# Two-layer graph network with segment-softmax aggregation over edge groups

A Trainium2 kernel in raw Bass, and a series of changes to it. Each change is traced through the code, then its result is given.

The kernel runs two message-passing layers over edges taken in groups of 512, each split into four blocks of 128. In layer 0 `lift0` copies gathered rows into `row_psum`, `add0` adds them to the edge rows, `turn0` and `maxima0` find running segment maxima, and `unturn0` with `weigh0` makes the softmax weights. `products0` then multiplies, `sums0` adds weights and products per destination with one-hot matmuls at data-dependent column offsets, and `merge0` folds the 512-column window into `acc`. Every engine runs its own software-pipelined list of stages through `sweep`, with hand-ordered tails in places. Counting semaphores such as `added`, `unturned`, `weighed`, `summed` and `merged` order the engines and protect the PSUM banks.

## The inputs

The reference program's inputs, by name, type and shape:

~~~text
x: float32 [6250, 128]
src: int32 [106250]
dst: int32 [106250]
edge_attr_128: float32 [106250, 128]
L0_gnn_phm_rule: float32 [4, 4, 4]
L0_gnn_W: float32 [4, 32, 32]
L0_gnn_bias: float32 [128]
L0_gnn_beta: float32 []
L1_gnn_W: float32 [128, 128]
L1_gnn_a: float32 [64]
~~~

## The kernel

This version passes the check below. Parts that the changes do not touch are left out, as marked.

~~~python
import concourse.bass as bass
from concourse import mybir
from contextlib import ExitStack
F32 = mybir.dt.float32
BF16 = mybir.dt.bfloat16
I32 = mybir.dt.int32
ALU = mybir.AluOpType
ACT = mybir.ActivationFunctionType
P = 128
def sweep(eng, count, unroll, stages, reach=2, until=None):
    def static_step(s):
        for lag, stage in stages:
            if 0 <= s - lag < count:
                stage(s - lag, (s - lag) % unroll, (s - lag) // unroll)
    turns = (count - 1) // unroll
    first = -(-(max(lag for lag, _ in stages) + reach) // unroll)
    for s in range(first * unroll):
        static_step(s)
    with eng.Fori(first, turns) as i:
        for u in range(unroll):
            for lag, stage in stages:
                stage(i * unroll + (u - lag), (u - lag) % unroll, i if u >= lag else i - 1)
    for s in range(turns * unroll, until or count + max(lag for lag, _ in stages)):
        static_step(s)
def straight(count, stages):
    for s in range(count + max(lag for lag, _ in stages)):
        for lag, stage in stages:
            if 0 <= s - lag < count:
                stage(s - lag)
def apart(eng):
    eng.nop(nofuse=True)
def later(item, n):
    return not isinstance(item, int) or item >= n
def gnn_kernel(nc, x_in, src_in, dst_in, ea_in, rule_in, w0_in, bias_in, beta_in, w1_in, a_in, out):
    N, D = x_in.shape
    E = src_in.shape[0]
    PH = rule_in.shape[0]
    DB = D // PH
    HD = a_in.shape[0] // 2
    H = D // HD
    GB = 4
    GE = GB * P
    RING = 8
    NG = -(-E // (GE * RING)) * RING
    NB = NG * GB
    CT = -(-NB // P)
    FULL = E // P
    NT = -(-N // P)
    LAST = N - (NT - 1) * P
    NBAT = -(-NT // GB)
    TW = D + 2 * H
    IN_BANK = 3
    BIG = 2.0 ** 126
    NOWHERE = -100000
    EPS = 1e-5
    WIN = GE
    HALF = RING // 2
    OFF = 512
    WXB = 4
    DVE_SLOTS = (1, 3)
    WGT = 4
    HRING = 4
    assert NT % GB == 1 and (NBAT - 1) % WXB == 0 and WGT == WXB and NG % RING == 0
    ctx = ExitStack()
    with ctx:
        def sb(name, shape, dt=F32):
            return ctx.enter_context(nc.sbuf_tensor(name, shape, dt))
        def sem(name):
            return ctx.enter_context(nc.semaphore(name))
        def sems(name, n):
            return [sem(f"{name}{i}") for i in range(n)]
        h_dram = nc.dram_tensor("h_dram", [N, D], F32, kind="Internal").ap()
        wx_dram = nc.dram_tensor("wx_dram", [N + WIN, TW], F32, kind="Internal").ap()
        flag_dram = nc.dram_tensor("flag_dram", [NB * P + P], BF16, kind="Internal").ap()
        blk_dram = nc.dram_tensor("blk_dram", [2, CT * P], I32, kind="Internal").ap()
# ... lines 76 to 119 left out
        FIN = 4
# ... lines 121 to 123 left out
        def over(buffer):
            flat = buffer[:, :, :] if len(buffer.shape) == 3 else buffer[:, :, :, :].rearrange("p a b c -> p a (b c)")
            return flat.rearrange("p a b -> p (a b)")[:, 0:CT * P].rearrange("p (t e) -> p t e", e=P)
        acc = sb("acc", [P, 2, N + WIN])
        msg = sb("msg", [P, RING, GB, TW])
        meta_g = sb("meta_g", [P, RING, 2 * GB], I32)
        flags = sb("flags", [P, 2, HALF * GE + 1], BF16)
        window = sb("window", [P, RING, GB, H])
        seg_max = sb("seg_max", [P, 2, GE])
        diff = sb("diff", [P, 2, GE])
        drop = sb("drop", [P, RING])
        scale = sb("scale", [P, RING])
        carried = sb("carried", [P, 2])
        wgt = sb("wgt", [P, WGT, GB, D])
        prod = sb("prod", [P, 2, GB, D])
        onehot = sb("onehot", [P, RING, GB, P])
        onehotT = sb("onehotT", [P, 2, GE])
        log_rows = msg[:, :, :, :].rearrange("p r b t -> p (r b t)")
        res = onehot[:, 0:FIN, :, :].rearrange("p s b d -> p s (b d)")
        above = wgt[:, :, :, :].rearrange("p s b d -> p s (b d)")
        logit_v = sb("logit_v", [P, GB * H])
        logit = sb("logit", [P, WGT, GB * H])
        logit_d = sb("logit_d", [P, 2, GB * H])
        dst_i, prev_i, src_i = (over(b).bitcast(I32) for b in (pos, elu_e, fin))
        dst_f, src_f, start_f = (over(b) for b in (aggT, hT, seg_max))
        sums = ctx.enter_context(nc.psum_tensor("sums", [P, 2, 2, WIN], F32))
        shift_psum = sums[:, 1, 0, :]
        wgt_psum = sums[:, 1, 1, :]
        head_wgt = sums[:, 1, 0, 0:GB * H]
        head_run = sums[0:H, 1, 1, :]
        banks = ctx.enter_context(nc.psum_tensor("banks", [P, 4, GE], F32))
        bank = [banks[:, i, :] for i in range(4)]
        row_psum = bank[2]
        own_sums = sums[:, 0, :, :]
        spare_sums0, spare_sums = banks[:, 2:4, :], banks[:, 0:2, :]
        iota_psum = bank[3][:, 0:P]
        LDX = 5
        const_ready = sem("const_ready")
        self_pool = sem("self_pool")
        pads_in = sem("pads_in")
        edges_in = sem("edges_in")
        weights_in = sem("weights_in")
        x_loaded = sems("x_loaded", LDX)
        node_pad = sem("node_pad")
        setup_dve = sem("setup_dve")
        base_found = sem("base_found")
        key_rows = sem("key_rows")
        dst_rows = sem("dst_rows")
        src_rows = sem("src_rows")
        table_T = sem("table_T")
        table_out = sem("table_out")
        flags_made = sem("flags_made")
        blk_made = sem("blk_made")
# ... lines 177 to 244 left out
        NE_DMA = 9
        W_DMA = 3 + 2 * PH + H
        self_res = sem("self_res")
        packed_ready = sem("packed_ready")
        def sweep_edges(eng, stages, until=None):
            sweep(eng, NG, RING, stages, reach=RING, until=until)
        def extent(b):
            return (1, LAST) if b == NBAT - 1 else (GB, P)
        def last(stage, back, **where):
            g = NG - 1 - back
            stage(g, g % RING, g // RING, **where)
        block = ctx.enter_context(nc.Block())
        def offsets(eng, g):
            word = eng.value_load(packed[0:1, bass.ds(g, 1)], min_val=0, max_val=(WIN - P) * (1 + OFF + OFF * OFF))
            parts = (word % OFF, word // OFF % OFF, word // (OFF * OFF))
            return [0] + [nc.s_assert_within(eng.snap(x), 0, WIN - P, skip_runtime_bounds_check_because=
                                             "9 bits each, made by a min with WIN - P") for x in parts]
        @block.sync
        def _(sp):
            def rows(flat, lo, n):
                return flat[lo:lo + n * P].rearrange("(c e) -> c e", e=P)
# ... lines 266 to 314 left out
            def store_h(b, u, use):
                sp.wait_ge(ln0_h[u], use + 1)
                if isinstance(b, int) and b == NBAT - 1:
                    sp.dma_start(h_dram[b * GE:N, :], wgt[0:LAST, u, 0, :]).then_inc(h_stored[u], 16)
                else:
                    sp.dma_start(h_dram[bass.ds(b * GE, GE), :].rearrange("(t p) d -> p t d", p=P),
                                 wgt[:, u, :, :]).then_inc(h_stored[u], 16)
            sweep(sp, NBAT, WXB, [(0, store_h)])
            def load_lists(g, s, use, k):
                half = slice(s, s + HALF)
                if later(g, RING):
                    sp.wait_ge(k["onehots"], g - (RING - HALF))
                    apart(sp)
                    if k is L0:
# ... lines 329 to 336 left out
            def load_flags(g, s, k, rows):
                if later(g, RING):
                    sp.wait_ge(k["dropped"], g - (RING - HALF))
                    apart(sp)
                run = flag_dram[bass.ds(g * GE, HALF * GE + 1)].rearrange("(a e) -> a e", a=1)
                sp.dma_start(flags[0:rows, s // HALF, :], run.to_broadcast([rows, HALF * GE + 1])
                             ).then_inc(k["flagged"][s // HALF], 16)
            def load0(g, s, use):
# ... lines 345 to 348 left out
                if isinstance(g, int) and (g + 1) * GE > E:
# ... lines 350 to 355 left out
                    if rest > 0:
                        sp.dma_start(msg[0:rest, s, whole, 0:D], ea_in[E - rest:E, :]).then_inc(L0["loaded"][s], 16)
                else:
                    sp.dma_start(msg[:, s, :, 0:D],
# ... lines 360 to 362 left out
            def flags0(g, s, use):
                if s % HALF == 0:
                    load_flags(g, s, L0, P)
            sp.wait_ge(pads_stored, 16)
            sweep_edges(sp, [(0, load0), (1, flags0)])
            sp.wait_ge(L0["onehots"], NG)
            for q in range(HRING):
                sp.wait_ge(L0["gathered"][q], 64 * (NG // HRING))
            load_lists(0, 0, 0, L1)
            def store_wx(b, u, use):
                sp.wait_ge(mid_wx, b + 1)
                if isinstance(b, int) and b == NBAT - 1:
                    sp.dma_start(wx_dram[b * GE:N, :], msg[0:LAST, u, 0, :]).then_inc(wx_stored[u], 16)
                else:
                    sp.dma_start(wx_dram[bass.ds(b * GE, GE), :].rearrange("(t p) d -> p t d", p=P),
                                 msg[:, u, :, :]).then_inc(wx_stored[u], 16)
            sweep(sp, NBAT, WXB, [(0, store_wx)])
            sp.wait_ge(packed_ready, 1)
# ... lines 381 to 392 left out
            def flags1(g, s, use):
                if s % HALF == 0:
                    load_flags(g, s, L1, H)
            sweep_edges(sp, [(0, load1), (2, flags1)])
            def store_out(b):
                t, r = extent(b)
                sp.wait_ge(fin_out, b + 1)
                if t == 1:
                    sp.dma_start(out[b * GE:N, :], res[0:r, b % FIN, 0:D]).then_inc(out_stored[b % FIN], 16)
                else:
                    sp.dma_start(out[b * GE:(b + 1) * GE, :].rearrange("(t p) d -> p t d", p=P),
                                 res[:, b % FIN, :].rearrange("p (t d) -> p t d", d=D)).then_inc(out_stored[b % FIN], 16)
# ... lines 405 to 407 left out
        def loads0(g):
            if (g + 1) * GE <= E:
                return 1
            left = max(E - g * GE, 0)
            return (left >= P) + (left % P > 0)
        @block.gpsimd
        def _(pool):
# ... lines 415 to 443 left out
            pool.memset(spare[:, :], 1.0).then_inc(self_pool, 1)
            pool.memset(zero_row[:, :], 0.0).then_inc(self_pool, 1)
            pool.memset(msg[:, :, :, :], 0.0).then_inc(self_pool, 1)
            pool.wait_ge(self_pool, 17)
            pool.memset(junk[:, :], 0.0).then_inc(const_ready, 1)
            def batch_numbers(b, u, done):
                n = 1 if isinstance(b, int) and b == NBAT - 1 else GB
                apart(pool)
                pool.tensor_copy(norm_b[:, u, :, 0:n], norm[:, :, bass.ds(b * GB, n)]).then_inc(done, 1)
            def numbers0(b, u, use):
                if later(b, WXB):
                    pool.wait_ge(ln0_h[u], use)
                batch_numbers(b, u, ln0_numbers)
            def residual(b, u, use):
                if u not in DVE_SLOTS:
                    pool.wait_ge(ln0_h[u], use + 1)
                    apart(pool)
                    last = isinstance(b, int) and b == NBAT - 1
                    t = GB if not last else 1
                    tiles = nodes[:, bass.ds(b * GB, t), :] if not last else nodes[:, b * GB:b * GB + 1, :]
                    pool.tensor_tensor(tiles, tiles, wgt[:, u, 0:t, :], ALU.add).then_inc(ln0_sum[u], 1)
            pool.wait_ge(normed, 1)
            sweep(pool, NBAT, WXB, [(0, numbers0), (2, residual)])
            for u in range(WXB):
                pool.wait_ge(h_stored[u], 16 * ((NBAT - 1 - u) // WXB + 1))
            def gather0(g, s, use):
                pool.wait_ge(L0["listed"][s // HALF], 16 * (use + 1))
                if later(g, HRING):
                    pool.wait_ge(L0["lifted"], g - (HRING - 1))
                apart(pool)
                for b in range(GB):
                    pool.indirect_dma_start(hg[:, s % HRING, b, :], None, h_dram,
                                            bass.IndirectOffsetOnAxis(ap=meta_g[:, s, b:b + 1], axis=0)
                                            ).then_inc(L0["gathered"][s % HRING], 16)
# ... lines 478 to 482 left out
            def add_bias(b):
                t = 1 if b == NBAT - 1 else GB
                tiles = nodes[:, b * GB:b * GB + t, :]
                pool.tensor_tensor(tiles, tiles, bias_all[:, :].rearrange("p (a d) -> p a d", a=1).to_broadcast([P, t, D]),
                                   ALU.add).then_inc(bias_added, 1)
            straight(NBAT, [(0, add_bias)])
            def near0(b):
                w = LAST if b == NBAT - 1 else GE
                seed = ring_h[:, b % HRING, 0:w]
                pool.wait_ge(mid_seed, b + 1)
                if b >= 2:
                    pool.wait_ge(mid_lifted, b - 1)
                pool.tensor_tensor(diff[:, b % 2, 0:w], acc[:, 1, b * GE:b * GE + w], seed, ALU.mult).then_inc(mid_near, 1)
                pool.wait_ge(mid_near, b + 1)
                pool.tensor_tensor(seed, acc[:, 0, b * GE:b * GE + w], seed, ALU.mult).then_inc(mid_quot, 1)
# ... lines 498 to 510 left out
            def residual_sum(b):
                if b % 2:
                    pool.wait_ge(fin_above, b // 2 + 1)
                    tiles = above[:, b % FIN, :].rearrange("p (t d) -> p t d", d=D)
                    pool.tensor_tensor(tiles, tiles, nodes[:, b * GB:(b + 1) * GB, :], ALU.add).then_inc(fin_sum, 1)
            straight(NBAT, [(0, residual_sum)])
        @block.scalar
        def _(act):
# ... lines 519 to 539 left out
            def logs(b):
                if b < RING:
                    return onehot[:, b, :, :].rearrange("p b n -> p (b n)")
                return log_rows[:, (b - RING) * GE:(b - RING + 1) * GE]
            def merge(g, s, use, k, read_out, where=own_sums):
                if not (isinstance(g, int) and g == 0):
                    node = act.value_load(blk_row[0:1, 1, bass.ds(g * GB, 1)], min_val=0, max_val=N - 1)
                act.wait_ge(k["summed"], g + 1)
                if isinstance(g, int) and g == 0:
                    if read_out is not None:
                        act.wait_ge(read_out, NBAT)
                    act.activation(acc[:, :, 0:WIN], where, ACT.Copy).then_inc(k["merged"], 1)
                    return
                act.wait_ge(k["factored"], g + 1)
                act.wait_ge(k["merged"], g)
                apart(act)
                act.activation(carried[:, :], acc[:, :, bass.ds(node, 1)].rearrange("p k a -> p (k a)"), ACT.Copy,
                               scale=scale[:, s:s + 1]).then_inc(k["acts"], 1)
                act.wait_ge(k["acts"], g)
                apart(act)
                act.activation(acc[:, 0, bass.ds(node, 1)], where[:, 0, 0:1], ACT.Identity,
                               bias=carried[:, 0:1])
                act.activation(acc[:, 1, bass.ds(node, 1)], where[:, 1, 0:1], ACT.Identity,
                               bias=carried[:, 1:2])
                act.activation(acc[:, :, bass.ds(node + 1, WIN - 1)], where[:, :, 1:WIN], ACT.Copy
                               ).then_inc(k["merged"], 1)
            act.wait_ge(weights_in, 16 * W_DMA)
            act.wait_ge(blk_loaded, 16)
            for u in range(WXB):
                if u not in DVE_SLOTS:
                    act.wait_ge(ln0_sum[u], (NBAT - 1 - u) // WXB + 1)
            def weigh0(g, s, use):
                act.wait_ge(L0["unturned"], g + 1)
                if later(g, WGT):
                    act.wait_ge(L0["summed"], g - (WGT - 1))
                act.activation(wgt[:, s % WGT, :, :], shift_psum.rearrange("p (b d) -> p b d", b=GB), ACT.Exp)
                if later(g, 1):
                    act.wait_ge(L0["multiplied"], g)
                act.activation(wgt_psum, shift_psum, ACT.Exp).then_inc(L0["weighed"], 1)
                act.wait_ge(L0["dropped"], g + 1)
                act.activation(scale[:, s:s + 1], drop[:, s:s + 1], ACT.Exp).then_inc(L0["factored"], 1)
            def merge0(g, s, use, where=own_sums):
                merge(g, s, use, L0, None, where)
            def lift0(g, s, use):
                turn = 2 * use + (s >= HRING)
                act.wait_ge(L0["gathered"][s % HRING], 64 * (turn + 1))
                if later(g, 1):
                    act.wait_ge(L0["added"], g)
                act.activation(row_psum, ring_h[:, s % HRING, :], ACT.Copy).then_inc(L0["lifted"], 1)
            sweep_edges(act, [(5, merge0), (0, lift0), (3, weigh0)], until=NG - 1)
            last(weigh0, 3)
            last(merge0, 5)
            last(weigh0, 2)
            last(lift0, 0)
            last(merge0, 4)
            last(weigh0, 1)
            last(merge0, 3, where=spare_sums0)
            last(weigh0, 0)
            last(merge0, 2)
            last(merge0, 1, where=spare_sums0)
            act.activation(spare[:, :], spare[:, :], ACT.Ln)
            last(merge0, 0)
            act.wait_ge(L0["merged"], NG)
            def log0(b):
                w = LAST if b == NBAT - 1 else GE
                act.activation(logs(b)[:, 0:w], acc[:, 1, b * GE:b * GE + w], ACT.Ln).then_inc(mid_log, 1)
            def seed0(b):
                w = LAST if b == NBAT - 1 else GE
                act.wait_ge(mid_log, b + 1)
                if b >= HRING:
                    act.wait_ge(mid_out, b - HRING + 1)
                act.activation(ring_h[:, b % HRING, 0:w], logs(b)[:, 0:w], ACT.Exp, scale=-1.0).then_inc(mid_seed, 1)
            def lift_near0(b):
                w = LAST if b == NBAT - 1 else GE
                act.wait_ge(mid_near, b + 1)
                if b >= HRING:
                    act.wait_ge(mid_agg, b - HRING + 1)
                act.activation(bank[b % HRING][:, 0:w], diff[:, b % 2, 0:w], ACT.Copy).then_inc(mid_lifted, 1)
# ... lines 618 to 632 left out
            def h1(b):
                if b >= 2:
                    act.wait_ge(mid_hT_psum, b - 1)
                for t in range(1 if b == NBAT - 1 else GB):
                    n = b * GB + t
                    ins = act.activation(hn[:, b % 2, t, :], nodes[:, n, :], ACT.Relu,
                                         bias=norm[:, 1, n:n + 1], scale=norm[:, 0, n:n + 1])
                ins.then_inc(mid_h, 1)
            straight(NBAT, [(0, h1)])
            def weigh1(g, s, use):
                act.wait_ge(L1["shifted"], g + 1)
                if later(g, 1):
                    act.wait_ge(L1["multiplied"], g)
                act.activation(head_wgt, logit_d[:, s % 2, :], ACT.Exp).then_inc(L1["headed"], 1)
                if later(g, WGT):
                    act.wait_ge(L1["summed"], g - (WGT - 1))
                act.activation(wgt[:, s % WGT, :, :].rearrange("p b (h d) -> p (b h) d", h=H),
                               logit_d[:, s % 2, :].rearrange("p (k a) -> p k a", a=1).to_broadcast([P, GB * H, HD]),
                               ACT.Exp).then_inc(L1["weighed"], 1)
                act.activation(scale[:, s:s + 1], bank[3][:, 64 + s:65 + s], ACT.Exp).then_inc(L1["factored"], 1)
            def spread1(g, s, use):
                act.wait_ge(L1["onehotsT"], g + 1)
                if later(g, 2):
                    act.wait_ge(L1["targets"], g - 1)
                act.activation(onehotT[:, s % 2, :], bank[0][:, :], ACT.Copy).then_inc(L1["spread"], 1)
            def merge1(g, s, use, where=own_sums):
                merge(g, s, use, L1, mid_agg, where)
            sweep_edges(act, [(5, weigh1), (1, spread1), (7, merge1)], until=NG + 2)
# ... lines 661 to 668 left out
            def elu(b):
# ... lines 670 to 678 left out
                act.wait_ge(fin_neg, b + 1)
                act.activation(below, below, ACT.Exp, scale=-1.0).then_inc(fin_exp, 1)
            straight(NBAT, [(0, elu)])
        @block.vector
        def _(dve):
            dve.memset(nodes[:, NT - 1, :], 0.0).then_inc(node_pad, 1)
            links = [0]
            def link(ins):
                links[0] += 1
                ins.then_inc(setup_dve, 1)
                dve.wait_ge(setup_dve, links[0])
            def statistics(b):
                apart(dve)
                for t in range(1 if isinstance(b, int) and b == NBAT - 1 else GB):
                    ins = dve.bn_stats(stats[:, bass.ds(b * GB + t, 1), :].rearrange("p a k -> p (a k)"),
                                       nodes[:, bass.ds(b * GB + t, 1), :].rearrange("p a d -> p (a d)"))
                ins.then_inc(measured, 1)
# ... lines 696 to 727 left out
            link(dve.tensor_tensor(start_f[:, :, :], dst_i[:, :, :], prev_i[:, :, :], ALU.not_equal))
            dve.tensor_scalar(flag_b[:, :, :], start_f[:, :, :], -BIG, None, ALU.mult).then_inc(flags_made, 1)
            dve.tensor_tensor(dst_f[:, :, :], dst_f[:, :, :], blk_f[:, :, 2:3].to_broadcast([P, CT, P]), ALU.subtract
                              ).then_inc(key_rows, 1)
# ... lines 732 to 739 left out
            def h0(b, u, use):
                if u in DVE_SLOTS:
# ... lines 742 to 754 left out
                    lnx = diff[:, 0, :].rearrange("p (t d) -> p t d", d=D)
                    dve.tensor_scalar(wgt[:, u, :, :], lnx, 0.0, None, ALU.max).then_inc(ln0_h[u], 1)
                    tiles = nodes[:, bass.ds(b * GB, GB), :]
                    dve.scalar_tensor_tensor(tiles, lnx, 0.0, tiles, ALU.max, ALU.add).then_inc(ln0_part, 2)
# ... lines 759 to 773 left out
            dve.tensor_scalar(neg_ident[:, :], ident[:, :], -1.0, None, ALU.mult)
            dve.tensor_scalar(beta_ident[:, :], ident[:, :], beta[:, 0:1], None, ALU.mult).then_inc(beta_ready, 1)
            for j in range(2):
                ins = dve.tensor_scalar(a_heads[:, j * H:(j + 1) * H], head_mask[:, :], a_col[:, j:j + 1], None, ALU.mult)
# ... lines 778 to 781 left out
            def one_hot(g, s, use, k):
                if later(g, RING):
                    dve.wait_ge(k["summed"], g - (RING - 1))
                dve.wait_ge(k["listed"][s // HALF], 16 * (use + 1))
                key = meta_g[:, s, GB:2 * GB].bitcast(F32)
                for b in range(GB):
                    ins = dve.tensor_scalar(onehot[:, s, b, :], iota_f[:, :], key[:, b:b + 1], None, ALU.is_equal)
                ins.then_inc(k["onehots"], 1)
            def segment_max(g, s, use, k, n, data):
                par = s % 2
# ... lines 792 to 804 left out
                if k is L0 and later(g, 2):
                    dve.wait_ge(L0["unturned"], g - 1)
                dve.tensor_tensor_scan(seg_max[0:n, par, ::-1], flag[:, GE:0:-1], run[:, ::-1], -BIG,
                                       ALU.add, ALU.max).then_inc(k["scanned"], 1)
                dve.wait_ge(k["scanned"], 2 * g + 2)
                if not (isinstance(g, int) and g == 0):
                    if later(g, RING):
                        dve.wait_ge(k["factored"], g - (RING - 1))
                    dve.scalar_tensor_tensor(drop[0:n, s:s + 1], run_end, seg_max[0:n, par, 0:1],
                                             flag[:, 0:1], ALU.subtract, ALU.add).then_inc(k["dropped"], 1)
                else:
                    dve.memset(drop[0:n, s:s + 1], 0.0).then_inc(k["dropped"], 1)
            def add0(g, s, use):
                base = sum(loads0(q) for q in range(s, min(g, NG) if isinstance(g, int) else 0, RING))
                want = 16 * (base + loads0(g)) if isinstance(g, int) else 16 * (use + 1)
                dve.wait_ge(L0["loaded"][s], want)
                apart(dve)
                dve.wait_ge(L0["lifted"], g + 1)
                dve.tensor_tensor(msg[:, s, :, 0:D], msg[:, s, :, 0:D],
                                  row_psum.rearrange("p (b d) -> p b d", b=GB), ALU.add
                                  ).then_inc(L0["added"], 1)
            def maxima0(g, s, use):
                dve.wait_ge(L0["msgT"], g + 1)
                segment_max(g, s, use, L0, P, bank[s % 2][:, :])
            def products0(g, s, use):
                if later(g, 2):
                    dve.wait_ge(L0["summed"], g - 1)
                dve.wait_ge(L0["weighed"], g + 1)
                dve.tensor_tensor(prod[:, s % 2, :, :], wgt_psum.rearrange("p (b d) -> p b d", b=GB), msg[:, s, :, 0:D],
                                  ALU.mult).then_inc(L0["multiplied"], 1)
            def one_hot0(g, s, use):
                if later(g, RING):
                    dve.wait_ge(L0["summed"], g - (RING - 1))
                dve.wait_ge(L0["listed"][s // HALF], 16 * (use + 1))
                key = meta_g[:, s, GB:2 * GB].bitcast(F32).rearrange("p (b a) -> p b a", a=1).to_broadcast([P, GB, P])
                steps = iota_psum.rearrange("p (a n) -> p a n", a=1).to_broadcast([P, GB, P])
                dve.tensor_tensor(onehot[:, s, :, :], steps, key, ALU.is_equal).then_inc(L0["onehots"], 1)
            dve.wait_ge(table_out, 2 * CT)
            link(dve.tensor_copy(iota_psum, iota_f[:, :]))
            sweep_edges(dve, [(0, add0), (0, one_hot0), (3, products0), (1, maxima0)], until=NG - 1)
            last(products0, 3)
            last(maxima0, 1)
            last(one_hot0, 0)
            last(add0, 0)
            last(products0, 2)
            last(maxima0, 0)
            last(products0, 1)
            last(products0, 0)
            dve.tensor_scalar(phm_neg[:, :], phm[:, :, :].rearrange("p j b -> p (j b)"), -1.0, None, ALU.mult
                              ).then_inc(phm_turned, 1)
            def quotient0(b):
                w = LAST if b == NBAT - 1 else GE
                dve.wait_ge(mid_quot, b + 1)
                dve.wait_ge(mid_lifted, b + 1)
                rows = ring_h[:, b % HRING, 0:w]
                dve.scalar_tensor_tensor(rows, bank[b % HRING][:, 0:w], 2.0, rows, ALU.subtract, ALU.mult).then_inc(mid_agg, 1)
            def finish0(b):
                last = b == NBAT - 1
                t = 1 if last else GB
                rows = LAST if last else P
                dve.wait_ge(mid_out, b + 1)
                dve.wait_ge(bias_added, b + 1)
                tiles = nodes[0:rows, b * GB:b * GB + t, :]
                dve.tensor_tensor(tiles, tiles, sums[0:rows, b % 2, 0, 0:t * D].rearrange("p (t d) -> p t d", d=D), ALU.add
                                  ).then_inc(self_res, 1)
                dve.wait_ge(self_res, b + 1)
# ... lines 871 to 874 left out
            def hT1(b, u, use):
                dve.wait_ge(mid_hT_psum, b + 1)
                if later(b, 2):
                    dve.wait_ge(mid_wx_psum, b - 1)
                w = P if isinstance(b, int) and b == NBAT - 1 else GE
                dve.tensor_copy(hT[:, u % 2, 0:w], bank[u % 2][:, 0:w]).then_inc(mid_hT, 1)
            def wx1(b, u, use):
                dve.wait_ge(mid_wx_psum, b + 1)
                if later(b, WXB):
                    dve.wait_ge(wx_stored[u], 16 * use)
                if not (isinstance(b, int) and b == NBAT - 1):
                    dve.tensor_copy(msg[:, u, IN_BANK, :], sums[:, u % 2, 1, 0:TW])
                t = 1 if isinstance(b, int) and b == NBAT - 1 else IN_BANK
                dve.tensor_copy(msg[:, u, 0:t, :], bank[2 + u % 2][:, 0:t * TW].rearrange("p (t d) -> p t d", d=TW)
                                ).then_inc(mid_wx, 1)
            sweep(dve, NBAT, WXB, [(1, hT1), (3, wx1)])
            def one_hot1(g, s, use):
                one_hot(g, s, use, L1)
            def logits1(g, s, use):
# ... lines 894 to 897 left out
                dve.tensor_tensor(logit_v[:, :].rearrange("p (b h) -> p b h", h=H),
                                  bank[1][:, 0:GB * H].rearrange("p (b h) -> p b h", h=H),
                                  msg[:, s, :, D:D + H], ALU.add).then_inc(L1["logits"], 1)
                dve.wait_ge(L1["logits"], 2 * g + 1)
                dve.scalar_tensor_tensor(logit[:, s % WGT, :], logit_v[:, :], 0.2, logit_v[:, :], ALU.mult, ALU.max
                                         ).then_inc(L1["logits"], 1)
            def maxima1(g, s, use):
                dve.wait_ge(L1["msgT"], g + 1)
                segment_max(g, s, use, L1, H, bank[2][0:H, :])
            def shift1(g, s, use):
                dve.wait_ge(L1["unturned"], g + 1)
                if later(g, 2):
                    dve.wait_ge(L1["weighed"], g - 1)
                dve.tensor_tensor(logit_d[:, s % 2, :], logit[:, s % WGT, :], bank[3][:, 0:GB * H], ALU.subtract
                                  ).then_inc(L1["shifted"], 1)
            def products1(g, s, use):
                if later(g, 2):
                    dve.wait_ge(L1["summed"], g - 1)
                dve.wait_ge(L1["headed"], g + 1)
                head = head_wgt.rearrange("p (b h a) -> p b h a", h=H, a=1).to_broadcast([P, GB, H, HD])
                dve.tensor_tensor(prod[:, s % 2, :, :].rearrange("p b (h d) -> p b h d", h=H), head,
                                  msg[:, s, :, 0:D].rearrange("p b (h d) -> p b h d", h=H), ALU.mult
                                  ).then_inc(L1["multiplied"], 1)
# ... lines 921 to 931 left out
            def divide(b):
                t, r = extent(b)
                inv = inv_head[0:r, b % 2, 0:t * H]
                y = ring_h[0:r, b % HRING, 0:t * D]
                den = sums[0:r, b % 2, b // 2 % 2, 0:t * D].rearrange("p (k d) -> p k d", d=HD)[:, :, 0:1]
                dve.wait_ge(fin_psum, b + 1)
                dve.reciprocal(inv.rearrange("p (k a) -> p k a", a=1), den).then_inc(fin_inv, 1)
# ... lines 939 to 950 left out
                    dve.scalar_tensor_tensor(above[0:r, b % FIN, 0:t * D].rearrange("p (t d) -> p t d", d=D),
                                             y.rearrange("p (t d) -> p t d", d=D), 0.0,
                                             nodes[0:r, b * GB:b * GB + t, :], ALU.max, ALU.add).then_inc(fin_pos, 1)
            def finish1(b):
                t, r = extent(b)
                if b % 2:
                    dve.wait_ge(fin_sum, b // 2 + 1)
                else:
                    dve.wait_ge(fin_pos, b // 2 + 1)
                dve.wait_ge(fin_exp, b + 1)
                if b >= FIN:
                    dve.wait_ge(out_stored[b % FIN], 16 * (b // FIN))
                dve.scalar_tensor_tensor(res[0:r, b % FIN, 0:t * D], bank[b % HRING][0:r, 0:t * D], -1.0,
                                         above[0:r, b % FIN, 0:t * D], ALU.add, ALU.add).then_inc(fin_out, 1)
            straight(NBAT, [(0, divide), (2, finish1)])
        @block.tensor
        def _(pe):
            pe.wait_ge(const_ready, 1)
            pe.matmul(bank[3][:, :], zero_row[0:1, 0:P], zero_row[0:1, :], start=True, stop=True)
            pe.wait_ge(dst_rows, 1)
            pe.matmul(bank[0][:, 0:CT], group_pick[:, :], dst_f[:, :, 0], start=True, stop=True).then_inc(base_found, 1)
            pe.wait_ge(src_rows, 1)
            pe.wait_ge(key_rows, 1)
            for t in range(CT):
                if t:
                    pe.wait_ge(table_out, 2 * t - 1)
                pe.transpose(bank[2][:, 0:P], src_f[:, t, :], ident[:, :]).then_inc(table_T, 1)
                if t:
                    pe.wait_ge(table_out, 2 * t)
                pe.transpose(bank[3][:, 0:P], dst_f[:, t, :], ident[:, :]).then_inc(table_T, 1)
            pe.wait_ge(weights_in, 16 * W_DMA)
            pe.wait_ge(a_made, 1)
            pe.transpose(bank[0][:, 0:D], w1[:, :], ident[:, :])
            pe.matmul(bank[0][:, D:TW], w1[:, :], a_heads[:, :], start=True, stop=True).then_inc(aug_psum, 1)
            pe.wait_ge(aug_ready, 1)
            pe.wait_ge(packed_ready, 1)
            for par in range(1):
                for j in range(2):
                    ins = pe.matmul(sums[:, par, j, :], zero_row[0:1, 0:P], zero_row[0:1, :], start=True, stop=True)
            def segment_sums(g, s, k, where=own_sums, free=0):
                par = s % 2
                offset = offsets(pe, g)
                pe.wait_ge(k["onehots"], g + 1)
                pe.wait_ge(k["multiplied"], g + 1)
                if free:
                    pe.wait_ge(k["weighed"], g + 1)
                if later(g, 1):
                    pe.wait_ge(k["merged"], g - free)
                for b in range(GB):
                    off = offset[b]
                    for j, (what, slot) in enumerate(((prod, par), (wgt, s % WGT))):
                        ins = pe.matmul(where[:, j, bass.ds(off, P)], what[:, slot, b, :], onehot[:, s, b, :],
                                        start=(b == 0), stop=(b == GB - 1), skip_group_check=True)
                ins.then_inc(k["summed"], 1)
            def turn0(g, s, use):
                pe.wait_ge(L0["added"], g + 1)
                if later(g, 2):
                    pe.wait_ge(L0["scanned"], 2 * g - 2)
                for b in range(GB):
                    ins = pe.matmul(bank[s % 2][:, b * P:(b + 1) * P], msg[:, s, b, 0:D], beta_ident[:, :],
                                    start=True, stop=True)
                ins.then_inc(L0["msgT"], 1)
            def unturn0(g, s, use):
                if later(g, 1):
                    pe.wait_ge(L0["weighed"], g)
                pe.matmul(shift_psum.rearrange("p (b d) -> p b d", b=GB), beta_ident[:, :], msg[:, s, :, 0:D],
                          start=True, stop=False, skip_group_check=True)
                pe.wait_ge(L0["scanned"], 2 * g + 2)
                for b in range(GB):
                    ins = pe.matmul(shift_psum[:, b * P:(b + 1) * P], seg_max[:, s % 2, b * P:(b + 1) * P], neg_ident[:, :],
                                    start=False, stop=(b == GB - 1), skip_group_check=True)
                ins.then_inc(L0["unturned"], 1)
            def sums0(g, s, use, where=own_sums, free=0):
                segment_sums(g, s, L0, where, free)
            pe.wait_ge(beta_ready, 1)
            sweep_edges(pe, [(4, sums0), (0, turn0), (2, unturn0)], until=NG - 1)
            last(unturn0, 2)
            last(sums0, 4)
            last(turn0, 0)
            last(unturn0, 1)
            pe.wait_ge(L0["onehots"], NG)
            pe.wait_ge(L0["added"], NG)
            last(sums0, 3, where=spare_sums0, free=1)
            last(sums0, 2, free=1)
            last(unturn0, 0)
            last(sums0, 1, where=spare_sums0, free=1)
            last(sums0, 0, free=1)
            pe.wait_ge(phm_ready, 1)
            pe.wait_ge(phm_turned, 1)
            def layer_out(b):
                last = b == NBAT - 1
                t, rows = (1, LAST) if last else (GB, P)
                if b >= 2:
                    pe.wait_ge(self_res, b - 1)
                pe.wait_ge(mid_agg, b + 1)
                for i in range(t):
                    ins = pe.matmul(sums[0:rows, b % 2, 0, i * D:(i + 1) * D],
                                    ring_h[:, b % HRING, i * P:i * P + rows], phm_neg[:, :], start=True, stop=True)
                ins.then_inc(mid_out, 1)
            straight(NBAT, [(0, layer_out)])
            def turn_h(b, u, use):
                pe.wait_ge(mid_h, b + 1)
                if later(b, 2):
                    pe.wait_ge(mid_hT, b - 1)
                for t in range(1 if isinstance(b, int) and b == NBAT - 1 else GB):
                    ins = pe.transpose(bank[u][:, t * P:(t + 1) * P], hn[:, u, t, :], ident[:, :])
                ins.then_inc(mid_hT_psum, 1)
            def layer_in(b, u, use):
# ... lines 1059 to 1063 left out
                for t in range(1 if isinstance(b, int) and b == NBAT - 1 else GB):
                    where = sums[:, u, 1, 0:TW] if t == IN_BANK else bank[2 + u][:, t * TW:(t + 1) * TW]
                    ins = pe.matmul(where, hT[:, u, t * P:(t + 1) * P], w1_aug[:, :], start=True, stop=True)
                ins.then_inc(mid_wx_psum, 1)
            sweep(pe, NBAT, 2, [(1, turn_h), (2, layer_in)])
            pe.wait_ge(mid_wx, NBAT)
            def onehotT1(g, s, use):
                pe.wait_ge(L1["onehots"], g + 1)
                if later(g, 1):
                    pe.wait_ge(L1["spread"], g)
                for b in range(GB):
                    ins = pe.transpose(bank[0][:, b * P:(b + 1) * P], onehot[:, s, b, :], ident[:, :])
                ins.then_inc(L1["onehotsT"], 1)
            def targets1(g, s, use):
                pe.wait_ge(L1["spread"], g + 1)
                pe.wait_ge(L1["windowed"][s], 16 * GB * (use + 1))
                if later(g, 1):
                    pe.wait_ge(L1["logits"], 2 * g - 1)
                for b in range(GB):
                    ins = pe.matmul(bank[1][:, b * H:(b + 1) * H], onehotT[:, s % 2, b * P:(b + 1) * P], window[:, s, b, :],
                                    start=True, stop=True)
                ins.then_inc(L1["targets"], 1)
            def turn1(g, s, use):
                pe.wait_ge(L1["logits"], 2 * g + 2)
                if later(g, 1):
                    pe.wait_ge(L1["scanned"], 2 * g - 1)
                for b in range(GB):
                    ins = pe.transpose(bank[2][0:H, b * P:(b + 1) * P], logit[:, s % WGT, b * H:(b + 1) * H], ident[:, :])
                ins.then_inc(L1["msgT"], 1)
            def unturn1(g, s, use):
# ... lines 1094 to 1101 left out
                ins.then_inc(L1["unturned"], 1)
            def sums1(g, s, use, where=own_sums, free=0):
                segment_sums(g, s, L1, where, free)
            sweep_edges(pe, [(4, turn1), (1, onehotT1), (7, sums1), (2, targets1), (4, unturn1)], until=NG + 2)
# ... lines 1106 to 1108 left out
            last(turn1, 0)
            pe.wait_ge(L1["spread"], NG)
            pe.wait_ge(L1["logits"], 2 * NG)
            last(sums1, 3, where=spare_sums, free=1)
            last(sums1, 2, free=1)
# ... lines 1114 to 1116 left out
            def turn_out(b):
# ... lines 1118 to 1124 left out
                ins.then_inc(fin_psum, 1)
            pe.wait_ge(L1["merged"], NG)
            straight(NBAT, [(0, turn_out)])
_INS = ["x", "src", "dst", "edge_attr_128", "L0_gnn_phm_rule", "L0_gnn_W", "L0_gnn_bias", "L0_gnn_beta",
        "L1_gnn_W", "L1_gnn_a"]
def kernel(**inputs):
# ... lines 1131 to 1135 left out
    for name in _INS:
# ... lines 1137 to 1140 left out
        args.append(nc.dram_tensor(f"in_{name}", a.shape, mybir.dt.from_np(a.dtype), kind="ExternalInput").ap())
    shape = _np.asarray(inputs["x"]).shape
    args.append(nc.dram_tensor("out_0", shape, F32, kind="ExternalOutput").ap())
# ... lines 1144 to 1147 left out
~~~

## The check

Each version is built for the chip and then run in the instruction-level simulator with its race detector on. The run must end, and the outputs must be finite and agree with the reference within bounds. A version can fail by a data race (a PSUM bank conflict among them), a semaphore race, a deadlock, NaN or inf, wrong values, a read of memory that it has not written, or a refusal by the build. The simulator fills memory that was never written with NaN and refuses most reads of bytes that still belong to an earlier tile.

## Change 1, to the kernel above

~~~diff
--- before.py
+++ after.py
@@ -1017,24 +1017,13 @@
                           start=True, stop=False, skip_group_check=True)
                 pe.wait_ge(L0["scanned"], 2 * g + 2)
                 for b in range(GB):
-                    ins = pe.matmul(shift_psum[:, b * P:(b + 1) * P], seg_max[:, s % 2, b * P:(b + 1) * P], neg_ident[:, :],
+                    ins = pe.matmul(bank[2][:, b * P:(b + 1) * P], seg_max[:, s % 2, b * P:(b + 1) * P], neg_ident[:, :],
                                     start=False, stop=(b == GB - 1), skip_group_check=True)
                 ins.then_inc(L0["unturned"], 1)
-            def sums0(g, s, use, where=own_sums, free=0):
-                segment_sums(g, s, L0, where, free)
+            def sums0(g, s, use):
+                segment_sums(g, s, L0)
             pe.wait_ge(beta_ready, 1)
-            sweep_edges(pe, [(4, sums0), (0, turn0), (2, unturn0)], until=NG - 1)
-            last(unturn0, 2)
-            last(sums0, 4)
-            last(turn0, 0)
-            last(unturn0, 1)
-            pe.wait_ge(L0["onehots"], NG)
-            pe.wait_ge(L0["added"], NG)
-            last(sums0, 3, where=spare_sums0, free=1)
-            last(sums0, 2, free=1)
-            last(unturn0, 0)
-            last(sums0, 1, where=spare_sums0, free=1)
-            last(sums0, 0, free=1)
+            sweep_edges(pe, [(4, sums0), (0, turn0), (2, unturn0)])
             pe.wait_ge(phm_ready, 1)
             pe.wait_ge(phm_turned, 1)
             def layer_out(b):
~~~

The change sends the `seg_max` matmuls of `unturn0` to `bank[2]` and replaces the tensor engine's hand-ordered layer 0 tail with a plain `sweep_edges`, so `sums0` always writes `own_sums`. Two things are to be checked: whether both halves of `unturn0` accumulate in the bank that `weigh0` reads, and whether each late `merge0` reads the banks that `sums0` wrote for its group.

In `unturn0` the first matmul writes `shift_psum`, which is `sums[:, 1, 0, :]`. The four `seg_max` matmuls now write `bank[2]`, which is also `row_psum`. Of these two `weigh0` reads only `shift_psum`, so the maximum is never subtracted there.

`bank[2]` also has a second writer. Scalar step 3 issues `lift0(3)`, which writes `row_psum` after `added` reaches 3, and only then `weigh0(0)`, the first wait on `unturned`. Tensor step 2 issues `turn0(2)`, which needs the same three adds, and then `unturn0(0)`, which waits for `scanned` 2 and for no lift. Nothing orders `lift0(3)` and `unturn0(0)`, so two engines write one bank at once. The Trainium skill, "PSUM — Partial Sum Buffer", calls this a collision that the hardware does not arbitrate.

At the second place `last(merge0, 3, where=spare_sums0)` and `last(merge0, 1, where=spare_sums0)` stay, while `sums0` writes `own_sums` for every group. Those merges read banks without their sums. That fault lies in the last groups; the collision comes at the fourth lift and is met first.

Verdict: it fails with a data race.

Result: the version failed with a data race.

~~~text
PsumBankConflict: PSUM bank conflict (core 0): Activation WRITE(banks) and the earlier PE WRITE(banks) both use PSUM bank 6, partitions 0-31, and nothing orders them: the earlier instruction is PE instruction #37 and engine Activation is only synchronized with PE instructions through #24. Two engines may not access one 2048-byte PSUM bank within the same 32-partition quadrant at the same time, reads included and whether or not their bytes overlap (here partitions 0-127 on PE and 0-127 on Activation): the bank is one single-ported RAM per partition and the hardware does not arbitrate. On trn2 the NEFF runs to completion and NRT reports TRAINIUM_NC_ERROR_TYPE_PSUM_COLLISION (NRT_EXEC_COMPLETED_WITH_ERR, code 1004), a colliding read can return corrupted data and a colliding Activation or DVE write is mostly dropped; measured for every pairing of a PE write, an Activation read or write and a DVE read or write in one block, clean across quadrants and across banks. Order the two with a semaphore wait, or put them on different banks. (neuron-cc's scheduler fences such pairs, in a pass concourse does not run; Tile serializes the accesses to each PSUM bank.)
[cut]
~~~

## Change 2, to the kernel above

~~~diff
--- before.py
+++ after.py
@@ -147,15 +147,13 @@
         dst_i, prev_i, src_i = (over(b).bitcast(I32) for b in (pos, elu_e, fin))
         dst_f, src_f, start_f = (over(b) for b in (aggT, hT, seg_max))
         sums = ctx.enter_context(nc.psum_tensor("sums", [P, 2, 2, WIN], F32))
-        shift_psum = sums[:, 1, 0, :]
+        row_psum = sums[:, 1, 0, :]
         wgt_psum = sums[:, 1, 1, :]
         head_wgt = sums[:, 1, 0, 0:GB * H]
         head_run = sums[0:H, 1, 1, :]
         banks = ctx.enter_context(nc.psum_tensor("banks", [P, 4, GE], F32))
         bank = [banks[:, i, :] for i in range(4)]
-        row_psum = bank[2]
-        own_sums = sums[:, 0, :, :]
-        spare_sums0, spare_sums = banks[:, 2:4, :], banks[:, 0:2, :]
+        own_sums, spare_sums = sums[:, 0, :, :], banks[:, 0:2, :]
         iota_psum = bank[3][:, 0:P]
         LDX = 5
         const_ready = sem("const_ready")
@@ -572,31 +570,21 @@
                 act.wait_ge(L0["unturned"], g + 1)
                 if later(g, WGT):
                     act.wait_ge(L0["summed"], g - (WGT - 1))
-                act.activation(wgt[:, s % WGT, :, :], shift_psum.rearrange("p (b d) -> p b d", b=GB), ACT.Exp)
+                act.activation(wgt[:, s % WGT, :, :], bank[2][:, :].rearrange("p (b d) -> p b d", b=GB), ACT.Exp)
                 if later(g, 1):
                     act.wait_ge(L0["multiplied"], g)
-                act.activation(wgt_psum, shift_psum, ACT.Exp).then_inc(L0["weighed"], 1)
+                act.activation(wgt_psum, bank[2][:, :], ACT.Exp).then_inc(L0["weighed"], 1)
                 act.wait_ge(L0["dropped"], g + 1)
                 act.activation(scale[:, s:s + 1], drop[:, s:s + 1], ACT.Exp).then_inc(L0["factored"], 1)
-            def merge0(g, s, use, where=own_sums):
-                merge(g, s, use, L0, None, where)
+            def merge0(g, s, use):
+                merge(g, s, use, L0, None)
             def lift0(g, s, use):
                 turn = 2 * use + (s >= HRING)
                 act.wait_ge(L0["gathered"][s % HRING], 64 * (turn + 1))
                 if later(g, 1):
                     act.wait_ge(L0["added"], g)
                 act.activation(row_psum, ring_h[:, s % HRING, :], ACT.Copy).then_inc(L0["lifted"], 1)
-            sweep_edges(act, [(5, merge0), (0, lift0), (3, weigh0)], until=NG - 1)
-            last(weigh0, 3)
-            last(merge0, 5)
-            last(weigh0, 2)
-            last(lift0, 0)
-            last(merge0, 4)
-            last(weigh0, 1)
-            last(merge0, 3, where=spare_sums0)
-            last(weigh0, 0)
-            last(merge0, 2)
-            last(merge0, 1, where=spare_sums0)
+            sweep_edges(act, [(5, merge0), (0, lift0), (3, weigh0)], until=NG + 4)
             act.activation(spare[:, :], spare[:, :], ACT.Ln)
             last(merge0, 0)
             act.wait_ge(L0["merged"], NG)
@@ -966,7 +954,6 @@
         @block.tensor
         def _(pe):
             pe.wait_ge(const_ready, 1)
-            pe.matmul(bank[3][:, :], zero_row[0:1, 0:P], zero_row[0:1, :], start=True, stop=True)
             pe.wait_ge(dst_rows, 1)
             pe.matmul(bank[0][:, 0:CT], group_pick[:, :], dst_f[:, :, 0], start=True, stop=True).then_inc(base_found, 1)
             pe.wait_ge(src_rows, 1)
@@ -1013,28 +1000,17 @@
             def unturn0(g, s, use):
                 if later(g, 1):
                     pe.wait_ge(L0["weighed"], g)
-                pe.matmul(shift_psum.rearrange("p (b d) -> p b d", b=GB), beta_ident[:, :], msg[:, s, :, 0:D],
+                pe.matmul(bank[2][:, :].rearrange("p (b d) -> p b d", b=GB), beta_ident[:, :], msg[:, s, :, 0:D],
                           start=True, stop=False, skip_group_check=True)
                 pe.wait_ge(L0["scanned"], 2 * g + 2)
                 for b in range(GB):
-                    ins = pe.matmul(shift_psum[:, b * P:(b + 1) * P], seg_max[:, s % 2, b * P:(b + 1) * P], neg_ident[:, :],
+                    ins = pe.matmul(bank[2][:, b * P:(b + 1) * P], seg_max[:, s % 2, b * P:(b + 1) * P], neg_ident[:, :],
                                     start=False, stop=(b == GB - 1), skip_group_check=True)
                 ins.then_inc(L0["unturned"], 1)
-            def sums0(g, s, use, where=own_sums, free=0):
-                segment_sums(g, s, L0, where, free)
+            def sums0(g, s, use):
+                segment_sums(g, s, L0)
             pe.wait_ge(beta_ready, 1)
-            sweep_edges(pe, [(4, sums0), (0, turn0), (2, unturn0)], until=NG - 1)
-            last(unturn0, 2)
-            last(sums0, 4)
-            last(turn0, 0)
-            last(unturn0, 1)
-            pe.wait_ge(L0["onehots"], NG)
-            pe.wait_ge(L0["added"], NG)
-            last(sums0, 3, where=spare_sums0, free=1)
-            last(sums0, 2, free=1)
-            last(unturn0, 0)
-            last(sums0, 1, where=spare_sums0, free=1)
-            last(sums0, 0, free=1)
+            sweep_edges(pe, [(4, sums0), (0, turn0), (2, unturn0)])
             pe.wait_ge(phm_ready, 1)
             pe.wait_ge(phm_turned, 1)
             def layer_out(b):
~~~

The change swaps the banks of `row_psum` and the shift, replaces the layer 0 tails on the tensor and scalar engines with plain sweeps into `own_sums`, and drops the zero matmul into `bank[3]`. Two things are to be checked: whether the vector engine's remaining hand-ordered tail meets every wait of the new sweeps without a cycle, and whether `lift0`, `add0` and `unturn0` keep their new banks exclusive.

The vector engine's sweep ends with step NG-2, so `add0(NG-2)` and `maxima0(NG-3)` are issued. Its tail opens with `products0(NG-4)`, which needs `weigh0(NG-4)` of scalar step NG-1. That stands behind `lift0(NG-1)`, which of the vector engine needs only `add0(NG-2)`, and it needs `unturn0(NG-4)` of tensor step NG-2. `add0(NG-1)` then frees `turn0(NG-1)` for `maxima0(NG-1)`. The products of NG-3, NG-2 and NG-1 need `weigh0` of scalar steps NG, NG+1 and NG+2, and `sums0` of NG-5, NG-4 and NG-3 from tensor steps NG-1, NG and NG+1. Each of those waits only on issued stages, so no circle closes. `last(merge0, 0)` takes group NG-1.

`row_psum` alternates: `add0(g)` waits for `lifted` g+1 and `lift0(g+1)` for `added` g+1, while `sums0` stays in `sums[:, 0]`. `bank[2]` alternates too: `unturn0(g)` waits for `weighed` g, incremented on the second read of `weigh0(g-1)`, and `weigh0(g)` for `unturned` g+1. With `spare_sums0` gone, no merge reads `bank[3]`, its own copy fills `iota_psum`, and `lift_near0` rewrites the bank before layer 1, so the dropped zeros serve no read.

Verdict: it passes the check.

Result: the version passed the check.

## Change 3, to the kernel above

~~~diff
--- before.py
+++ after.py
@@ -586,17 +586,7 @@
                 if later(g, 1):
                     act.wait_ge(L0["added"], g)
                 act.activation(row_psum, ring_h[:, s % HRING, :], ACT.Copy).then_inc(L0["lifted"], 1)
-            sweep_edges(act, [(5, merge0), (0, lift0), (3, weigh0)], until=NG - 1)
-            last(weigh0, 3)
-            last(merge0, 5)
-            last(weigh0, 2)
-            last(lift0, 0)
-            last(merge0, 4)
-            last(weigh0, 1)
-            last(merge0, 3, where=spare_sums0)
-            last(weigh0, 0)
-            last(merge0, 2)
-            last(merge0, 1, where=spare_sums0)
+            sweep_edges(act, [(5, merge0), (0, lift0), (3, weigh0)], until=NG + 4)
             act.activation(spare[:, :], spare[:, :], ACT.Ln)
             last(merge0, 0)
             act.wait_ge(L0["merged"], NG)
~~~

The change replaces the scalar engine's hand-ordered layer 0 tail with `sweep_edges` until `NG + 4`, so every `merge0` reads `own_sums`. Two things are to be checked: whether `merge0` reads each of the last four groups from the banks where the tensor engine's `sums0` put it, and whether the `merged` wait with `free=1` keeps `sums0` from writing `own_sums` while `merge0` reads it.

The tensor engine's tail still issues `last(sums0, 3, where=spare_sums0, free=1)` and `last(sums0, 1, where=spare_sums0, free=1)`. Groups NG-4 and NG-2 therefore land in `banks[:, 2:4, :]`, and groups NG-3 and NG-1 in `own_sums`. The scalar sweep passes no `where`, so `merge0(NG-4)` and `merge0(NG-2)` read `own_sums`, which does not hold their sums.

With `free=1`, `sums0(NG-3)` waits for `merged` to reach `g - free`, NG-4, which covers merges only through group NG-5. It also needs `weighed` NG-2, and `weigh0(NG-3)` stands in scalar step NG, ahead of `merge0(NG-4)` in step NG+1. `merge0(NG-4)` waits for `summed` NG-3, which `sums0(NG-4)` supplies directly before `sums0(NG-3)` on the tensor queue.

So `sums0(NG-3)` may write `own_sums` while `merge0(NG-4)` reads it through `where[:, 0, 0:1]`, and no count separates them. That is a matmul write against an activation read in one bank. The wrong sums are a second fault in the same merge, but values are compared only after the run, and the race is met during it.

Verdict: it fails with a data race.

Result: the version failed with a data race.

~~~text
PsumBankConflict: PSUM bank conflict (core 0): Activation READ(sums) and the earlier PE WRITE(sums) both use PSUM bank 0, partitions 0-31, and nothing orders them: the earlier instruction is PE instruction #3534 and engine Activation is only synchronized with PE instructions through #3527. Two engines may not access one 2048-byte PSUM bank within the same 32-partition quadrant at the same time, reads included and whether or not their bytes overlap (here partitions 0-127 on PE and 0-127 on Activation): the bank is one single-ported RAM per partition and the hardware does not arbitrate. On trn2 the NEFF runs to completion and NRT reports TRAINIUM_NC_ERROR_TYPE_PSUM_COLLISION (NRT_EXEC_COMPLETED_WITH_ERR, code 1004), a colliding read can return corrupted data and a colliding Activation or DVE write is mostly dropped; measured for every pairing of a PE write, an Activation read or write and a DVE read or write in one block, clean across quadrants and across banks. Order the two with a semaphore wait, or put them on different banks. (neuron-cc's scheduler fences such pairs, in a pass concourse does not run; Tile serializes the accesses to each PSUM bank.)
[cut]
~~~

## Change 4, on top of change 2

~~~diff
--- before.py
+++ after.py
@@ -829,15 +829,7 @@
                 dve.tensor_tensor(onehot[:, s, :, :], steps, key, ALU.is_equal).then_inc(L0["onehots"], 1)
             dve.wait_ge(table_out, 2 * CT)
             link(dve.tensor_copy(iota_psum, iota_f[:, :]))
-            sweep_edges(dve, [(0, add0), (0, one_hot0), (3, products0), (1, maxima0)], until=NG - 1)
-            last(products0, 3)
-            last(maxima0, 1)
-            last(one_hot0, 0)
-            last(add0, 0)
-            last(products0, 2)
-            last(maxima0, 0)
-            last(products0, 1)
-            last(products0, 0)
+            sweep_edges(dve, [(0, add0), (0, one_hot0), (3, products0), (1, maxima0)])
             dve.tensor_scalar(phm_neg[:, :], phm[:, :, :].rearrange("p j b -> p (j b)"), -1.0, None, ALU.mult
                               ).then_inc(phm_turned, 1)
             def quotient0(b):
@@ -954,6 +946,7 @@
         @block.tensor
         def _(pe):
             pe.wait_ge(const_ready, 1)
+            pe.matmul(bank[3][:, :], zero_row[0:1, 0:P], zero_row[0:1, :], start=True, stop=True)
             pe.wait_ge(dst_rows, 1)
             pe.matmul(bank[0][:, 0:CT], group_pick[:, :], dst_f[:, :, 0], start=True, stop=True).then_inc(base_found, 1)
             pe.wait_ge(src_rows, 1)
~~~

The change replaces the vector engine's hand-ordered layer 0 tail with a plain `sweep_edges` and puts the opening zero matmul into `bank[3]` back. Two things are to be checked: whether the sweep's order of `add0`, `one_hot0`, `products0` and `maxima0` over the last groups meets the other engines' waits without a cycle, and whether the zero matmul precedes every write to `bank[3]` whose data is later read.

In step s the scalar engine's `merge0(s-5)`, `lift0(s)` and `weigh0(s-3)` wait for `sums0(s-5)`, `add0(s-1)`, `unturn0(s-3)` and `products0(s-4)`, all issued by step s-1. On the vector engine `add0(s)` and `products0(s-3)` need `lift0(s)` and `weigh0(s-3)` of scalar step s; `products0(s-3)` also needs `sums0(s-5)`, and `maxima0(s-1)` needs `turn0(s-1)` and `unturn0(s-3)`, all of tensor step s-1. On the tensor engine `sums0(s-4)` needs `merge0(s-5)`, `turn0(s)` needs `add0(s)`, and `unturn0(s-2)` needs `weigh0(s-3)`, all of step s. Each of these waits points to an earlier step or runs scalar, vector, tensor within one. Steps from NG on only omit stages, and vector step NG+2 issues `products0(NG-1)`. No circle exists.

The zero matmul is the tensor engine's first instruction after `const_ready`. The Trainium skill, "TensorE: Matmul & The Clock Gate", states that matmuls complete in program order, so it precedes the transposes into `bank[3][:, 0:P]`. The `iota_psum` copy follows `dve.wait_ge(table_out, 2 * CT)`, so the zeros overwrite nothing that is read.

Verdict: it passes the check.

Result: the version passed the check.

## Change 5, on top of change 4

~~~diff
--- before.py
+++ after.py
@@ -946,7 +946,6 @@
         @block.tensor
         def _(pe):
             pe.wait_ge(const_ready, 1)
-            pe.matmul(bank[3][:, :], zero_row[0:1, 0:P], zero_row[0:1, :], start=True, stop=True)
             pe.wait_ge(dst_rows, 1)
             pe.matmul(bank[0][:, 0:CT], group_pick[:, :], dst_f[:, :, 0], start=True, stop=True).then_inc(base_found, 1)
             pe.wait_ge(src_rows, 1)
~~~

The change removes the tensor engine's opening matmul of `zero_row` into the whole of `bank[3]`, in a version whose layer 0 sums all go to `own_sums`. Two things are to be checked: whether every remaining read of `bank[3]`, among them those through `iota_psum` and in `weigh1` and `shift1`, covers only columns already written, and whether every `merge` reads banks other than `bank[3]`.

`iota_psum` is `bank[3][:, 0:P]`, 128 columns. `link(dve.tensor_copy(iota_psum, iota_f[:, :]))` writes all of them and waits for that write before the sweep whose `one_hot0` reads them. The setup transposes into `bank[3]` fill the same 128 columns. `shift1` reads columns 0 to `GB * H - 1` and `weigh1` reads column `64 + s`. Both run in layer 1, behind `lift_near0`, which at `b` = 3 writes `bank[3][:, 0:w]` on all partitions. Since `(NBAT - 1) % WXB == 0`, batch 3 is never the last one, so `w` is `GE`, 512 columns. `layer_out` waits for `mid_agg`, which `quotient0` raises only after `mid_lifted`, so this write comes before layer 1.

`merge` reads its `where` argument over all 512 columns. `merge0` passes none and gets `own_sums`, `sums[:, 0, :, :]`, which the loop `for par in range(1)` fills with zeros in both banks before the first group. The only other name defined for sums is `spare_sums`, `banks[:, 0:2, :]`, so no merge touches `bank[3]`, and the removed zeros had no reader.

Verdict: it passes the check.

Result: the version passed the check.
